# A change to a kernel

A Trainium2 kernel in Tile for eight cores. Each change is traced through the code before it is run; then its result is given, and at the end why.

## The kernel

This version passes the check below. Parts that the changes do not touch are left out, as marked.

~~~python
import numpy as np
import ml_dtypes
import concourse.bass as bass
import concourse.tile as tile
from concourse import mybir
BF = mybir.dt.bfloat16
F32 = mybir.dt.float32
FR = mybir.dt.float32r
ALU = mybir.AluOpType
AF = mybir.ActivationFunctionType
AX = mybir.AxisListType
L = 4
NE = 16
FF = 176
CAP = 640.0
LIFT = 0.0
TRIES = 1
DENSE_ = 0.0
ACT_SET = "natural_log_exp_and_others"
def input_shard_spec():
    ax = ("core_a", "core_b", "hbm")
    return {"L0_attn_x": (ax, None, None), "L0_c": (ax, None)}
class Buf:
    def __init__(self, make=None, tile=None, ready=0.0):
        self.make, self.t, self.ready = make, tile, ready
        self.writers, self.readers = [], []
        self.psum = False
    def __getitem__(self, k):
        return self.t[k]
class Op:
    __slots__ = ("eng", "cost", "fn", "deps", "users", "prio", "nleft", "ready", "end", "bufs", "table", "idx", "bias", "psum", "inner", "wc")
class Planner:
    LAT = 0.17
    SAME = {"PE": 0.0, "DVE": 0.07, "ACT": 0.06, "POOL": 0.06}
    SWITCH = 1.3
    SLACK, FILL, START, DENSE = 0.1, 0.27, 4.0, DENSE_
    def __init__(self, nbanks):
        self.ops, self.done = [], {}
        self.free = {"PE": 0.0, "DVE": 0.0, "ACT": 0.0, "POOL": 0.0}
        self.banks = [0.0] * nbanks
        self.table = None
        self.lift = 0.0
        self.filler = None
        self.cols = []
    def op(self, eng, cost, fn, r=(), w=(), pw=(), after=(), table=None, bias=0.0, wc=None):
        o = Op()
        o.eng, o.cost, o.fn, o.table, o.bias = eng, cost, fn, table, bias + self.lift
        deps = set(after)
        ready = 0.0
        for b in r:
            deps.update(b.writers)
            ready = max(ready, b.ready)
        for b in w:
            deps.update(b.writers)
            deps.update(b.readers)
        for b in r:
            b.readers.append(o)
        for b in list(w) + list(pw):
            b.writers.append(o)
        o.deps, o.ready = deps, ready
        o.wc = cost / 0.00053 if wc is None else wc
        o.bufs = list(dict.fromkeys(list(r) + list(w) + list(pw)))
        o.end = None
        o.idx = len(self.ops)
        self.ops.append(o)
        return o
    def _plan(self, ops, noise):
        nleft = [len(o.inner) for o in ops]
        ready = [o.ready for o in ops]
        end = [0.0] * len(ops)
        free = dict(self.free)
        banks = list(self.banks)
        table = self.table
# ... lines 74 to 83 left out
        order = []
        while len(order) < len(ops):
# ... lines 86 to 121 left out
            if e == "PE" and self.filler:
# ... lines 123 to 129 left out
                if st > self.START and sum(c for _, c in cols) < self.DENSE:
                    fill += 1
                    if st - t < self.FILL:
                        st = t + self.FILL
                    cols.append((st, 512))
                cols.append((st + o.cost, o.wc))
            end[i] = free[e] = st + o.cost
            order.append((i, fill))
            for b in o.bufs:
                left[b] -= 1
                if b.psum and left[b] == 0:
                    banks[bank[b]] = end[i] + self.LAT
            for u in o.users:
                nleft[u] -= 1
                ready[u] = max(ready[u], end[i] + (self.SAME[e] if ops[u].eng == e else self.LAT))
                if nleft[u] == 0:
                    avail[ops[u].eng].append(u)
        return max(end), order, bank, end, free, banks, table, cols
    def run(self, tries=1):
        ops, self.ops = self.ops, []
        pos = {o: i for i, o in enumerate(ops)}
        for o in ops:
            o.users = []
            o.psum = [b for b in o.bufs if b.psum]
        for o in ops:
            o.inner = [d for d in o.deps if d.end is None]
            for d in o.inner:
                d.users.append(pos[o])
            for d in o.deps:
                if d.end is not None:
                    o.ready = max(o.ready, d.end + (self.SAME[o.eng] if d.eng == o.eng else self.LAT))
        for o in reversed(ops):
            o.prio = o.cost + max([ops[u].prio + (self.SAME[o.eng] if ops[u].eng == o.eng else self.LAT) for u in o.users], default=0.0)
        rng = np.random.default_rng(1)
        best, noise = None, np.ones(len(ops))
        for t in range(tries):
            cur = noise if t == 0 else noise * np.exp(0.03 * rng.standard_normal(len(ops)) * (rng.random(len(ops)) < 0.3))
            r = self._plan(ops, cur)
            if r is not None and (best is None or r[0] <= best[0]):
                best, noise = r, cur
        assert best is not None, "no operation can run"
        _, order, bank, end, self.free, self.banks, self.table, self.cols = best
        for i, fill in order:
            o = ops[i]
            o.end = end[i]
            for _ in range(fill):
                self.filler()
            for b in o.bufs:
                if b.t is None and (b.make is not None):
                    b.t = b.make(bank[b]) if b.psum else b.make()
            o.fn()
        return best[0]
def _constants():
    p = np.arange(128)
    ident = np.eye(128)
# ... lines 185 to 200 left out
    return np.concatenate(cols, axis=1).astype(ml_dtypes.bfloat16), off
def kernel(tc, ins, outs):
    nc = tc.nc
    out = outs[0]
    V, S, T, G = nc.vector, nc.scalar, nc.tensor, nc.gpsimd
    pid = nc.sync.partition_id()
    I = {k.replace("L0_", ""): v for k, v in ins.items()}
    cnp, coff = _constants()
    cdram = nc.inline_tensor(cnp, name="consts")
    rm = (np.arange(8)[None, :] < np.arange(8)[:, None]).astype(np.float32)
    rdram = nc.inline_tensor(rm, name="rankmask")
    s3 = np.zeros((3, 512), np.float32)
    s3[0, :256] = 1.0
    s3[1, 256:] = 1.0
    s3[2, :] = 1.0
    sdram = nc.inline_tensor(s3.astype(ml_dtypes.bfloat16), name="halves")
    from contextlib import ExitStack
    with ExitStack() as es:
        P = lambda name, bufs, **k: es.enter_context(tc.tile_pool(name=name, bufs=bufs, **k))
        cp = P("const", 1)
        wp = P("work", 2)
        sp = P("small", 4)
        ps = P("psum", 1, space=bass.MemoryType.PSUM)
        pl = Planner(7)
        warm = cp.tile([128, 512], BF, name="warm")
        V.memset(warm[:], 1.0)
        sink = ps.tile([128, 512], F32, tag="sink", name="sink")
        pl.filler = lambda: T.matmul(sink[:], lhsT=warm[:, 0:128], rhs=warm[:], start=True, stop=True)
        op = pl.op
        A = lambda n, b=0: 0.09 + 0.00078 * n + (0.09 if b else 0)
        D = lambda n: 0.07 + 0.00104 * n
        Q = lambda n: 0.07 + 0.00052 * n
        M = lambda n: 0.00053 * n
        def psb(name, dt=F32, cols=512):
            b = Buf(make=lambda bank: ps.tile([128, cols], dt, tag="b%d" % bank, name=name))
            b.psum = True
            return b
        def wbuf(shape, dt, tag, bufs=2):
            return Buf(make=lambda: wp.tile(shape, dt, tag=tag, name=tag, bufs=bufs))
        def cbuf(shape, dt, name, ready=0.0):
            return Buf(tile=cp.tile(shape, dt, name=name), ready=ready)
# ... lines 242 to 247 left out
        CT = cbuf([128, cnp.shape[1]], BF, "consts_sb", 3.2)
        nc.sync.dma_start(out=CT[:], in_=cdram[:, :])
        sel3 = cbuf([3, 512], BF, "sel3", 4.0)
        b3 = cbuf([3, L * 128], BF, "b3", 4.5)
# ... lines 252 to 254 left out
        QN = ["attn_Wq", "attn_Wk", "attn_Wv", "attn_Wo"]
# ... lines 256 to 282 left out
        nc.sync.dma_start(out=rows[:, 0, :], in_=I["attn_g2"][L - 1:L, :].to_broadcast([128, 128]))
        nc.sync.dma_start(out=rows[:, 1, :], in_=I["attn_be2"][L - 1:L, :].to_broadcast([128, 128]))
        nc.sync.dma_start(out=rows[:, 2, :], in_=I["attn_gf"][:].unsqueeze(0).to_broadcast([128, 128]))
        nc.sync.dma_start(out=rows[:, 3, :], in_=I["attn_bef"][:].unsqueeze(0).to_broadcast([128, 128]))
        xN2 = cbuf([128, 2, 2, 128], BF, "xN2", 22.0)
        nc.sync.dma_start(out=xN2[:], in_=I["attn_x"][0, :, :].rearrange("(s p j) d -> p s j d", s=2, j=2))
        rw = cbuf([128, NE], BF, "rw", 22.0)
        rb = cbuf([1, NE], BF, "rb", 22.0)
        nc.sync.dma_start(out=rw[:], in_=I["ffn_router_w"][:, :])
        nc.sync.dma_start(out=rb[:], in_=I["ffn_router_b"][:].unsqueeze(0))
        rmask = cbuf([128, 8], F32, "rmask", 22.0)
        nc.sync.dma_start(out=rmask[:], in_=rdram[bass.ds(pid, 1), :].to_broadcast([128, 8]))
        gA = cbuf([128, 17, 128], BF, "gA", 40.0)
        uA = cbuf([128, 17, 128], BF, "uA", 40.0)
        gB = cbuf([128, 18, 64], BF, "gB", 40.0)
        uB = cbuf([128, 18, 64], BF, "uB", 40.0)
        dA = cbuf([128, 17, 128], BF, "dA", 40.0)
        dB = cbuf([128, 9, 128], BF, "dB", 40.0)
        C = lambda n: CT[:, coff[n][0]:coff[n][1]]
        ident, keep, neg, hm, kvm, upper, ones, lower = (C(n) for n in ("ident", "keep", "neg", "hm", "kvm", "upper", "ones", "lower"))
        keep8 = keep.unsqueeze(1).to_broadcast([128, 8, 64])
        neg8 = neg.unsqueeze(1).to_broadcast([128, 8, 64])
        mhalf = cbuf([128, 4], F32, "mhalf")
        V.memset(mhalf[:], -0.5)
# ... lines 307 to 310 left out
        hmf = cbuf([128, 4], F32, "hmf")
        op("POOL", 0.2, lambda: G.tensor_copy(out=hmf[:], in_=hm), [CT], [hmf])
        epr = cbuf([1, 32], F32, "epr")
        G.memset(epr[:], 1e-6)
# ... lines 315 to 317 left out
        for s in range(2):
            op("POOL", 0.6, lambda s=s: G.memset(V18[s][:], 0.0), [], [V18[s]], bias=-500.0)
            op("POOL", 0.2, lambda s=s: (G.memset(V18[s][0:64, :, :, 0, 8:9], 1.0), G.memset(V18[s][64:128, :, :, 1, 8:9], 1.0)), [], [V18[s]], bias=-500.0)
        V9 = []
        for s in range(2):
            V9.append([])
            for i in range(2):
                t = cbuf([128, 2, 16, 9], BF, "v9_%d%d" % (s, i))
                op("POOL", 0.35, lambda t=t: G.memset(t[:], 1.0), [], [t], bias=-500.0 - 100 * i)
                V9[s].append(t)
        def expert_zero():
            G.memset(gB[:, :, 48:64], 0.0)
            G.memset(gB[:, 17, 0:48], 0.0)
            G.memset(uB[:, :, 48:64], 0.0)
            G.memset(uB[:, 17, 0:48], 0.0)
            G.memset(dB[32:64, :, :], 0.0)
            G.memset(dB[96:128, :, :], 0.0)
            G.memset(dB[64:96, 8, :], 0.0)
        zero = op("POOL", 4.0, expert_zero, [], [gB, uB, dB], bias=-1000.0)
        zero.ready = 15.0
        def expert_loads():
            for (a, b, w, sw) in ((gA, gB, "ffn_w_gate", "ffn_sw_gate"), (uA, uB, "ffn_w_up", "ffn_sw_up")):
                nc.sync.dma_start(out=a[:, 0:16, :], in_=I[w][:, :, 0:128].rearrange("e d f -> d e f"))
                nc.sync.dma_start(out=b[:, 0:16, 0:48], in_=I[w][:, :, 128:176].rearrange("e d f -> d e f"))
                nc.sync.dma_start(out=a[:, 16, :], in_=I[sw][:, 0:128])
                nc.sync.dma_start(out=b[:, 16, 0:48], in_=I[sw][:, 128:176])
            nc.sync.dma_start(out=dA[:, 0:16, :], in_=I["ffn_w_down"][:, 0:128, :].rearrange("e f d -> f e d"))
            wdB = I["ffn_w_down"][:, 128:176, :].rearrange("(i two) f d -> two f i d", two=2)
            nc.sync.dma_start(out=dB[0:48, 0:8, :], in_=wdB[0])
            nc.sync.dma_start(out=dB[64:112, 0:8, :], in_=wdB[1])
            nc.sync.dma_start(out=dA[:, 16, :], in_=I["ffn_sw_down"][0:128, :])
            nc.sync.dma_start(out=dB[0:48, 8, :], in_=I["ffn_sw_down"][128:176, :])
        def stats(src, view, first=None):
            mk = lambda shape, tag: Buf(make=lambda: sp.tile(shape, F32, tag=tag, name=tag, bufs=10))
            st, mv, ve, rs = [mk([128, 6], "st") for _ in range(2)], mk([128, 2, 2], "mv"), mk([128, 2], "ve"), mk([128, 2], "rs")
            for j in range(2):
                op("DVE", 0.2, lambda j=j: V.bn_stats(out=st[j][:], in_=view(src)[:, j, :]), [src], [st[j]])
            for j in range(2):
                op("DVE", 0.075, lambda j=j: V.bn_aggr(out=mv[:, j, :], in_=st[j][:]), [st[j]], pw=[mv])
            op("DVE", 0.07, lambda: V.tensor_scalar(out=ve[:], in0=mv[:, :, 1], scalar1=1e-5, scalar2=None, op0=ALU.add), [mv], [ve])
            op("POOL", 0.67, lambda: G.tensor_tensor(out=rs[:], in0=ve[:], in1=mhalf[:, 0:2], op=ALU.pow), [ve], [rs])
            return mv, rs
        def ln_T(src, view, scale, shift, cb, name):
            mv, rs = stats(src, view)
            zt = psb("zt")
            for j in range(2):
                z = wbuf([128, 128], F32, "z", 8)
                op("DVE", 0.27, lambda j=j, z=z: V.tensor_scalar(out=z[:], in0=view(src)[:, j, :], scalar1=mv[:, j, 0:1], scalar2=rs[:, j:j + 1],
                                                            op0=ALU.subtract, op1=ALU.mult), [src, mv, rs], [z])
                op("PE", 0.14, lambda j=j, z=z: T.transpose(zt[:, 128 * j:128 * j + 128], z[:], idf[:]), [z, idf], [zt], wc=128)
            xT = wbuf([128, 256], FR, name, 4)
            op("ACT", A(256, 1), lambda: S.activation(out=xT[:], in_=zt[:, 0:256], func=AF.Identity, scale=scale(), bias=shift()), [zt, cb], [xT])
            return xT
# ... lines 371 to 374 left out
        op("DVE", 0.07, lambda: V.tensor_copy(out=cf[:, 0:1], in_=cT[:]), [cT], [cf])
        op("ACT", 0.1, lambda: S.activation(out=cf[:, 1:2], in_=cf[:, 0:1], func=AF.Tanh, scale=0.5), [cf], [cf])
        op("DVE", 0.07, lambda: V.scalar_tensor_tensor(out=cf[:, 2:3], in0=cf[:, 1:2], scalar=1.0, in1=cf[:, 0:1], op0=ALU.add, op1=ALU.mult), [cf], [cf])
        op("DVE", 0.14, lambda: V.tensor_scalar(out=sc[:], in0=cf[:, 2:3].to_broadcast([128, 128]), scalar1=0.5, scalar2=None, op0=ALU.mult), [cf], [sc])
        def mod_mm():
            for i in range(2):
                T.matmul(mcp[:, i:i + 1], lhsT=wmod[:, 128 * i:128 * i + 128], rhs=sc[:, 0:1], start=(i == 0), stop=(i == 1))
        op("PE", 0.1, mod_mm, [wmod, sc], [mcp])
        def mod_ev():
            V.tensor_copy(out=mcol[:, 0:1], in_=mcp[:, 0:1])
            V.tensor_scalar(out=mcol[:, 1:2], in0=mcp[:, 1:2], scalar1=1.0, scalar2=None, op0=ALU.add)
        op("DVE", 0.2, mod_ev, [mcp], [mcol])
        op("DVE", 0.14, lambda: V.tensor_copy(out=idf[:], in_=ident), [CT], [idf])
        op("DVE", 0.14, lambda: V.tensor_copy(out=idr[:], in_=ident), [CT], [idr])
        X = [ln_T(xN, lambda b, s=s: b[:, 2 * s:2 * s + 2, :], lambda: mcol[:, 1:2], lambda: mcol[:, 0:1], mcol, "xT%d" % s) for s in range(2)]
# ... lines 390 to 393 left out
        op("POOL", 0.6, lambda: G.tensor_copy(out=w1[0][:], in_=w1b0[:]), [w1b0], [w1[0]])
        for l in range(1, L):
            for i in range(4):
                op("POOL", 0.25, lambda i=i, l=l: G.tensor_copy(out=wqr[l][i][:], in_=wqbr[:, i, l - 1, :]), [wqbr], [wqr[l][i]], bias=-1000.0)
            op("POOL", 0.6, lambda l=l: G.tensor_copy(out=w1[l][:], in_=w1br[:, l - 1, :]), [w1br], [w1[l]], bias=-1000.0)
# ... lines 399 to 401 left out
        op("DVE", 0.12, lambda: V.tensor_copy(out=cols[:], in_=pv[:, 0:32]), [pv], [cols])
        col = lambda i, l: (lambda: cols[:, 4 * i + l:4 * i + l + 1])
        def v2(t):
            return t[:, 0:256].rearrange("p (j d) -> p j d", d=128)
        b1c = lambda l, f: cols[:, 16 + 4 * l + f:16 + 4 * l + f + 1]
        def qkv(l, s, prev, eload):
# ... lines 408 to 411 left out
            op("PE", M(512), lambda: T.matmul(pq[:], lhsT=b3[:, lw], rhs=sel3[:], start=True, stop=False), [b3, sel3], [pq], after=prev, wc=12)
            def mm():
                T.matmul(pq[:, 0:256], lhsT=wqr[l][0][:], rhs=xT[:], start=False, stop=False)
                T.matmul(pq[:, 256:512], lhsT=wqr[l][1][:], rhs=xT[:], start=False, stop=True)
# ... lines 416 to 423 left out
                op("DVE", D(256), lambda c=c: V.scalar_tensor_tensor(out=f[:, c], in0=e[:, c], scalar=1.0, in1=pq[:, c], op0=ALU.min, op1=ALU.max), [pq], [fb], pw=[f], after=[ee[-1]])
# ... lines 425 to 428 left out
            def mmv():
                T.matmul(pv_[:, 0:256], lhsT=ones[0:1, :], rhs=brow[0:1, 0, lw].unsqueeze(1).to_broadcast([1, 2, 128]), start=True, stop=False)
                for j in range(2):
                    T.matmul(pv_[:, 128 * j:128 * j + 128], lhsT=xT[:, 128 * j:128 * j + 128], rhs=wqr[l][2][:], start=False, stop=(j == 1))
# ... lines 433 to 440 left out
                op("POOL", 0.45, lambda i=i, rr=rr: G.tensor_copy(out=v18[rr, :, :, i, 0:8], in_=v9[rr, :, :, 0:8]), [v9], pw=[v18], after=prev18[s])
            qx = wbuf([128, 4, 256], BF, "qx%d" % s, 1)
            def mk(h):
                o, i, m = qx[:, h, :], f[:, 0:256], hm[:, h:h + 1]
                if h >= 2:
                    S.activation(out=o, in_=i, func=AF.Copy, scale=hmf[:, h:h + 1])
                else:
                    V.tensor_scalar(out=o, in0=i, scalar1=m, scalar2=None, op0=ALU.mult)
# ... lines 449 to 452 left out
            def tr():
                for j in range(2):
                    T.transpose(pk[:, 128 * j:128 * j + 128], f[:, 256 + 128 * j:256 + 128 * j + 128], ident)
# ... lines 456 to 460 left out
        def scores(s, d):
            Ss = []
            f, qx = d["f"], d["qx"]
            for g in range(4):
                pscore = psb("pscore")
                rg = slice(32 * g, 32 * g + 32)
                act = g >= 3
                def mm(pscore=pscore, rg=rg, act=act, g=g):
                    for jj in range(2):
                        for ab in range(2):
                            t0 = 128 * jj + 64 * ab
                            T.matmul(pscore[64 * ab:64 * ab + 64, 256 * jj:256 * jj + 256].rearrange("p (h t) -> p h t", h=4),
                                     lhsT=f[rg, 256 + t0:256 + t0 + 64], rhs=qx[rg, :, t0:t0 + 64],
                                     start=(jj == 0), stop=(not act and jj == 1), tile_position=(32 * g, 64 * ab),
                                     skip_group_check=True)
                    if act:
                        T.matmul(pscore[:], lhsT=ident, rhs=neg8, start=False, stop=True, skip_group_check=True)
# ... lines 478 to 483 left out
                    op("DVE", D(512), lambda Sg=Sg, pr=pr: V.tensor_tensor(out=Sg[:], in0=pr(), in1=keep8, op=ALU.mult), [pscore], [Sg])
# ... lines 485 to 501 left out
                def emit(part=part):
                    for n, (o, rr, m) in part:
                        d = D_[m // 2]
                        T.matmul(pstate[:, o:o + 144], lhsT=d["kN"][rr, m % 2, :], rhs=d["v9"][rr, m % 2, :, :].rearrange("p h e -> p (h e)"),
                                 start=(n == first), stop=(n == last), skip_group_check=True)
# ... lines 507 to 510 left out
            op("DVE", D(144 * (c1 - c0)), lambda: V.tensor_tensor(
                out=t[:], in0=pstate[:, 0:144 * (c1 - c0)].rearrange("p (c e) -> p c e", e=144),
                in1=kvm.unsqueeze(1).to_broadcast([128, c1 - c0, 144]), op=ALU.mult), [pstate], [t])
# ... lines 514 to 519 left out
            def eps():
                T.matmul(o9()[:, :, :, 8], lhsT=onr[:], rhs=epr[:], start=True, stop=False, skip_group_check=True)
            op("PE", 0.1, eps, [onr, epr], [po], after=Ss[0].writers, wc=0)
            def intra(g):
                for h in range(4 * g, 4 * g + 4):
                    for jj in range(2):
                        T.matmul(po[64 * jj:64 * jj + 64, 18 * h:18 * h + 18], lhsT=Ss[g][:, 4 * jj + h % 4, :],
                                 rhs=v18[:, jj, h, :, :].rearrange("p b e -> p (b e)"),
                                 start=False, stop=False, skip_group_check=True)
# ... lines 529 to 532 left out
            def inter():
                for ab in range(2):
                    for jj in range(2):
                        c = 4 * s + 2 * jj + ab
                        pj = slice(64 * jj, 64 * jj + 64)
                        t0 = 128 * jj + 64 * ab
                        if c:
                            t, i = stt[c]
                            T.matmul(o9()[pj, :, ab, :], lhsT=d["f"][:, t0:t0 + 64], rhs=t[:, i, :].rearrange("p (h e) -> p h e", e=9),
                                     start=False, stop=(ab == 1), skip_group_check=True)
# ... lines 543 to 548 left out
                op("DVE", 0.2, lambda ab=ab, at=at: V.tensor_tensor(out=at[:], in0=o9()[:, :, ab, 0:8],
                                                                    in1=den[:, :, ab].unsqueeze(2).to_broadcast([128, 16, 8]), op=ALU.mult), [po, den], [at])
# ... lines 551 to 554 left out
        def project(l, s, attT, d, den):
# ... lines 556 to 558 left out
            def res():
                T.matmul(pr_[:, 0:256], lhsT=ones[0:1, :], rhs=brow[0:1, 1, lw].unsqueeze(1).to_broadcast([1, 2, 128]), start=True, stop=False)
                for j in range(2):
                    jc = slice(128 * j, 128 * j + 128)
                    T.matmul(pr_[:, jc], lhsT=xT[:, jc], rhs=idr[:], start=False, stop=False)
            op("PE", 0.5, res, [xT, brow], [pr_], after=den.writers, wc=256)
            def mm():
                for j in range(2):
                    jc = slice(128 * j, 128 * j + 128)
                    T.matmul(pr_[:, jc], lhsT=attT[:, j, :, :].rearrange("p b q -> p (b q)"), rhs=wqr[l][3][:], start=False, stop=(j == 1))
# ... lines 569 to 571 left out
        def ffn(l, s, x1, den, gload):
# ... lines 573 to 578 left out
            py = psb("py")
            gts = [wbuf([128, 2, 256], BF, "gt%d%d" % (s, f)) for f in range(2)]
            for fp in range(2):
                def mm(fp=fp):
                    for i in range(2):
                        f = 2 * fp + i
                        T.matmul(phs[fp][:, 256 * i:256 * i + 256], lhsT=w1[l][:, 128 * f:128 * f + 128], rhs=x1[:], start=(i == 0), stop=(i == 1),
                                 skip_group_check=True)
                op("PE", M(512), mm, [x1, w1[l]], [phs[fp]])
            def res():
                T.matmul(py[:, 0:256], lhsT=ones[0:1, :], rhs=brow[0:1, 2, lw].unsqueeze(1).to_broadcast([1, 2, 128]), start=True, stop=False)
                for j in range(2):
                    T.matmul(py[:, 128 * j:128 * j + 128], lhsT=cut(x1, j), rhs=idr[:], start=False, stop=False)
# ... lines 592 to 597 left out
                def mm2(fp=fp):
                    for i in range(2):
                        for j in range(2):
                            T.matmul(py[:, 128 * j:128 * j + 128], lhsT=cut(gts[fp][:, i, :], j), rhs=w2[l][:, 2 * fp + i, :], start=False,
                                     stop=(fp == 1 and i == 1 and j == 1))
# ... lines 603 to 607 left out
        pys = None
        def both(fn):
            r = []
            for s in range(2):
                pl.lift = LIFT * (1 - s)
                r.append(fn(s))
            pl.lift = 0.0
            return r
        tdum = cbuf([1, 2], F32, "tdum")
        op("DVE", 0.05, lambda: V.memset(tdum[:], 0.0), [], [tdum])
        def preload(table, func, after):
            return op("ACT", 0.1, lambda: S.activation(out=tdum[:, 1:2], in_=tdum[:, 0:1], func=func), [tdum], after=after, table=table)
        for l in range(L):
# ... lines 621 to 623 left out
            SS = both(lambda s: scores(s, Dd[s]))
# ... lines 625 to 633 left out
            if l < L - 1:
                X = both(lambda s: ln_T(pys[s], v2, col(2, l), col(3, l), cols, "xT%d" % s))
# ... lines 636 to 641 left out
        for i, m in enumerate((0, 3)):
            ab = wbuf([128, 128], F32, "ab%d" % i, 1)
            sg = wbuf([128, 128], F32, "sg%d" % i, 1)
            op("ACT", 0.2, lambda ab=ab, m=m: S.activation(out=ab[:], in_=modr[:, m, :], func=AF.Abs), [modr], [ab])
            def fix(ab=ab, sg=sg, m=m, i=i):
                G.tensor_scalar(out=ab[:], in0=ab[:], scalar1=0.25, scalar2=2.0, op0=ALU.max, op1=ALU.mult)
                G.tensor_scalar(out=sg[:], in0=modr[:, m, :], scalar1=0.0, scalar2=-0.5, op0=ALU.is_ge, op1=ALU.add)
                G.tensor_tensor(out=gab[:, i, :], in0=ab[:], in1=sg[:], op=ALU.mult)
# ... lines 650 to 654 left out
        op("POOL", 0.4, lambda: G.tensor_tensor(out=gaA[:], in0=gab[:, 0, :], in1=rows[:, 2, :], op=ALU.mult), [gab, rows], [gaA])
        op("POOL", 0.4, lambda: G.tensor_tensor(out=gaB[:], in0=gab[:, 0, :], in1=rows[:, 3, :], op=ALU.mult), [gab, rows], [gaB])
        op("POOL", 1.1, lambda: G.tensor_tensor(out=xb[:], in0=xN2[:].rearrange("p s j d -> p (s j) d"),
                                                in1=gaB[:].unsqueeze(1).to_broadcast([128, 4, 128]), op=ALU.add), [xN2, gaB], [xb])
        op("POOL", 0.4, lambda: G.tensor_scalar(out=cb1[:], in0=modr[:, 2, :], scalar1=1.0, scalar2=None, op0=ALU.add), [modr], [cb1])
# ... lines 660 to 664 left out
        hhT = cbuf([128, 512], BF, "hhT")
        hlT = cbuf([128, 512], BF, "hlT")
        def ln_N(src, view, dst, scale, sbuf, shift, hbuf):
            mv, rs = stats(src, view)
            for j in range(2):
                t = wbuf([128, 128], F32, "z", 8)
                op("DVE", 0.21, lambda j=j, t=t: V.scalar_tensor_tensor(out=t[:], in0=view(src)[:, j, :], scalar=mv[:, j, 0:1], in1=scale(), op0=ALU.subtract, op1=ALU.mult), [src, mv, sbuf], [t])
                op("DVE", 0.21, lambda j=j, t=t: V.scalar_tensor_tensor(out=dst[:, j, :], in0=t[:], scalar=rs[:, j:j + 1], in1=shift(j), op0=ALU.mult, op1=ALU.add), [t, rs, hbuf], pw=[dst])
# ... lines 673 to 678 left out
            op("DVE", D(256), lambda s=s: V.tensor_tensor(out=hl[s][:], in0=h2[s][:], in1=hh[s][:], op=ALU.subtract), [h2[s], hh[s]], [hl[s]])
            for src, dst, e in ((hh[s], hhT, "ACT"), (hl[s], hlT, "DVE")):
                pt = psb("pt", BF, 512)
                def tr(pt=pt, src=src):
                    for j in range(2):
                        T.transpose(pt[:, 128 * j:128 * j + 128], src[:, j, :], ident)
# ... lines 685 to 688 left out
        def rmm():
            T.matmul(plg[:, 0:64], lhsT=ones[0:1, :], rhs=rb[0:1, :].unsqueeze(1).to_broadcast([1, 4, 16]), start=True, stop=False)
            for j in range(4):
                jc = slice(128 * j, 128 * j + 128)
                T.matmul(plg[:, 16 * j:16 * j + 16], lhsT=hhT[:, jc], rhs=rw[:], start=False, stop=False)
                T.matmul(plg[:, 16 * j:16 * j + 16], lhsT=hlT[:, jc], rhs=rw[:], start=False, stop=(j == 3))
        op("PE", 0.6, rmm, [hhT, hlT, rb, rw], [plg])
        mx = cbuf([128, 4, 8], F32, "mx")
        def mxs():
            for j in range(4):
                V.max(out=mx[:, j, :], in_=plg[:, 16 * j:16 * j + 16])
# ... lines 700 to 702 left out
        op("DVE", 0.15, lambda: V.tensor_tensor(out=selb[:], in0=lg4(), in1=mx[:, :, 1:2].to_broadcast([128, 4, 16]), op=ALU.is_ge), [plg, mx], [selb])
# ... lines 704 to 706 left out
        def cmm():
            T.matmul(pc3(0, 5), lhsT=upper, rhs=bc(0, 5), start=True, stop=False, skip_group_check=True)
            T.matmul(pc3(0, 2), lhsT=upper, rhs=bc(1, 2), start=False, stop=False, skip_group_check=True)
            T.matmul(pc3(2, 5), lhsT=lower, rhs=bc(0, 3), start=False, stop=False, skip_group_check=True)
            T.matmul(pc3(2, 5), lhsT=ones, rhs=bc(1, 3), start=False, stop=False, skip_group_check=True)
            for i in (2, 3):
                T.matmul(pc3(2, 4), lhsT=upper, rhs=bc(i, 2), start=False, stop=False, skip_group_check=True)
                T.matmul(pc3(4, 5), lhsT=ones, rhs=bc(i, 1), start=False, stop=False, skip_group_check=True)
            for i in (0, 2):
                T.matmul(pc3(i + 1, i + 2), lhsT=ident, rhs=bc(i, 1), start=False, stop=(i == 2), skip_group_check=True)
        op("PE", 0.9, cmm, [selb], [pc])
        cnt = cbuf([128, 5, 16], F32, "cnt")
        op("DVE", 0.15, lambda: V.tensor_copy(out=cnt[:], in_=pc3(0, 5)), [pc], [cnt])
        lg = cbuf([128, 4, 16], F32, "lg")
        op("DVE", 0.15, lambda: V.tensor_tensor(out=lg[:], in0=lg4(), in1=mx[:, :, 0:1].to_broadcast([128, 4, 16]), op=ALU.subtract), [plg, mx], [lg])
        ex = cbuf([128, 4, 16], F32, "ex")
        op("ACT", 0.15, lambda: S.activation(out=ex[:], in_=lg[:], func=AF.Exp), [lg], [ex], table="exp")
        wgt = cbuf([128, 4, 16], F32, "wgt")
        zs = cbuf([128, 3, 4], F32, "zs")
        def wts():
            V.tensor_tensor(out=wgt[:], in0=ex[:], in1=selb[:], op=ALU.mult)
            V.tensor_reduce(out=zs[:, 0, :], in_=ex[:], axis=AX.X, op=ALU.add)
            V.tensor_reduce(out=zs[:, 1, :], in_=wgt[:], axis=AX.X, op=ALU.add)
            V.scalar_tensor_tensor(out=zs[:, 2, :], in0=zs[:, 0, :], scalar=1e-9, in1=zs[:, 1, :], op0=ALU.mult, op1=ALU.add)
            V.reciprocal(out=zs[:, 2, :], in_=zs[:, 2, :])
            V.tensor_tensor(out=wgt[:], in0=wgt[:], in1=zs[:, 2, :].unsqueeze(2).to_broadcast([128, 4, 16]), op=ALU.mult)
        op("DVE", 1.0, wts, [ex, selb], [zs, wgt])
        ET = mybir.EngineType
        engs = {ET.PE, ET.DVE, ET.Activation, ET.Pool}
        with tc.manual_schedule(engines=engs):
            pl.run(TRIES)
        expert_loads()
        call = cbuf([128, 8, 16], F32, "call")
        with tc.collective(replica_groups=[list(range(8))], shared_outs=[call[:]], sems=1) as cc:
            (recv,) = cc.sems
            inc = cc.remote_dma_broadcast_einops(call[:], cnt[:, 4, :], remote_sem=recv, repeat="R p f -> S p R f")
            cc.wait_inc(recv, inc, acquire=[call[:]])
        call.ready = max(pl.free.values()) + 3.0
        cm = cbuf([128, 8, 16], F32, "cm")
        base = cbuf([128, 16], F32, "base")
        pos = cbuf([128, 4, 16], F32, "pos")
        wb = cbuf([128, 4, 16], BF, "wb")
        def poss():
            V.tensor_tensor(out=cm[:], in0=call[:], in1=rmask[:].unsqueeze(2).to_broadcast([128, 8, 16]), op=ALU.mult)
            V.tensor_reduce(out=base[:], in_=cm[:].rearrange("p r e -> p e r"), axis=AX.X, op=ALU.add)
            V.tensor_tensor(out=pos[:], in0=cnt[:, 0:4, :], in1=base[:].unsqueeze(1).to_broadcast([128, 4, 16]), op=ALU.add)
            V.scalar_tensor_tensor(out=wb[:], in0=pos[:], scalar=CAP, in1=wgt[:], op0=ALU.is_lt, op1=ALU.mult)
        op("DVE", 0.8, poss, [call, cnt, wgt], [cm, base, pos, wb])
        yT = psb("yT")
        ndown = [0]
        order = [16] + list(range(16))
        units = []
        sgs = {}
        def gate(key, lhsT):
            pg = psb("pg")
            sgt = cbuf([128, 512], BF, "sg_%s%d" % key)
            op("PE", M(512), lambda: T.matmul(pg[:], lhsT=lhsT(), rhs=hhT[:], start=True, stop=True), [hhT, gA, gB], [pg])
            op("ACT", A(512), lambda: S.activation(out=sgt[:], in_=pg[:], func=AF.Silu), [pg], [sgt], table="silu")
            sgs[key] = sgt
        total = 17 * 1 + 9
        def down(h, K, lhsT):
            def mm():
                T.matmul(yT[:], lhsT=lhsT(), rhs=h[0:K, :], start=(ndown[0] == 0), stop=(ndown[0] == total - 1), skip_group_check=True)
                ndown[0] += 1
            op("PE", M(512), mm, [h, dA, dB], [yT])
        def xw_of(e, pool):
            pw = psb("pw")
            def mm():
                for j in range(4):
                    T.matmul(pw[:, 128 * j:128 * j + 128], lhsT=wb[:, j, e:e + 1].to_broadcast([128, 128]), rhs=ident,
                             start=(j == 0), stop=(j == 3))
            op("PE", M(512), mm, [wb], [pw])
            xw = wbuf([128, 512], BF, "xw", 6)
            if pool:
                ws = wbuf([128, 512], BF, "ws", 4)
                op("ACT", A(512), lambda: S.copy(out=ws[:], in_=pw[:]), [pw], [ws])
                op("POOL", 1.1, lambda: G.tensor_tensor(out=xw[:], in0=ws[:], in1=hhT[:], op=ALU.mult), [ws, hhT], [xw])
            else:
                op("DVE", D(512), lambda: V.tensor_tensor(out=xw[:], in0=pw[:], in1=hhT[:], op=ALU.mult), [pw, hhT], [xw])
            return xw
        def up(K, mms, key, rd):
            pu = psb("pu")
            op("PE", M(512), lambda: [T.matmul(pu[a:b, :], lhsT=lt(), rhs=x[:], start=True, stop=True) for a, b, lt, x in mms], rd, [pu])
            h = wbuf([128, 512], BF, "h", 6)
            sgt = sgs[key]
            op("DVE", D(512), lambda: V.tensor_tensor(out=h[0:K, :], in0=pu[0:K, :], in1=sgt[0:K, :], op=ALU.mult), [pu, sgt], [h])
            return h
        for e in order:
            gate(("a", e), lambda e=e: gA[:, e, :])
            if e % 2 == 0:
                gate(("b", e // 2), lambda e=e: gB[:, e:e + 2, :].rearrange("p a f -> p (a f)"))
        for i in (8, 0, 1, 2, 3, 4, 5, 6, 7):
            ee = (2 * i, 2 * i + 1) if i < 8 else (16,)
            xws = [hhT if e == 16 else xw_of(e, e % 3 != 0) for e in ee]
            for e, xw in zip(ee, xws):
                h = up(128, [(0, 128, lambda e=e: uA[:, e, :], xw)], ("a", e), [uA, xw])
                down(h, 128, lambda e=e: dA[:, e, :])
            K = 64 * len(ee)
            h = up(K, [(64 * n, 64 * n + 64, lambda n=n, i=i: uB[:, 2 * i + n, :], xw) for n, xw in enumerate(xws)], ("b", i), [uB] + xws)
            down(h, K, lambda i=i, K=K: dB[0:K, i, :])
        gbc = cbuf([128, 1], F32, "gbc")
        pgb = psb("pgb")
        op("PE", 0.2, lambda: T.transpose(pgb[:, 0:128], gab[:, 1, :], idf[:]), [gab, idf], [pgb])
        op("ACT", 0.1, lambda: S.copy(out=gbc[:], in_=pgb[:, 0:1]), [pgb], [gbc])
        resT = cbuf([128, 512], F32, "resT")
        mine = cbuf([128, 512], BF, "mine")
        for s in range(2):
            res = cbuf([128, 2, 128], F32, "res%d" % s)
            g2 = lambda: gab[:, 1, :].unsqueeze(1).to_broadcast([128, 2, 128])
            def rs_(s=s, res=res):
                G.tensor_tensor(out=res[:], in0=h2[s][:], in1=g2(), op=ALU.mult)
                G.tensor_tensor(out=res[:], in0=res[:], in1=x2[s][:], op=ALU.add)
            op("POOL", 1.3, rs_, [h2[s], x2[s], gab], [res], bias=5.0)
            prs = psb("prs")
            def trs(s=s, res=res, prs=prs):
                for j in range(2):
                    T.transpose(prs[:, 128 * j:128 * j + 128], res[:, j, :], idf[:])
            op("PE", 0.4, trs, [res], [prs])
            op("ACT", A(256), lambda s=s, prs=prs: S.copy(out=resT[:, 256 * s:256 * s + 256], in_=prs[:, 0:256]), [prs], [resT])
        for s in range(2):
            sl = slice(256 * s, 256 * s + 256)
            oT = wbuf([128, 256], BF, "oT")
            op("DVE", D(256), lambda oT=oT, sl=sl: V.scalar_tensor_tensor(out=oT[:], in0=yT[:, sl], scalar=gbc[:], in1=resT[:, sl], op0=ALU.mult, op1=ALU.add), [yT, gbc, resT], [oT])
            pot = psb("pot", BF, 256)
            def tro(oT=oT, pot=pot):
                for j in range(2):
                    T.transpose(pot[:, 128 * j:128 * j + 128], oT[:, 128 * j:128 * j + 128], ident)
            op("PE", 0.2, tro, [oT], [pot])
            op("ACT", A(256), lambda pot=pot, sl=sl: S.copy(out=mine[:, sl], in_=pot[:]), [pot], [mine])
        with tc.manual_schedule(engines=engs):
            pl.run()
        every = cp.tile([128, 8, 512], BF, name="every")
        with tc.collective(replica_groups=[list(range(8))], shared_outs=[every[:]], sems=1) as cc:
            (recv,) = cc.sems
            inc = cc.remote_dma_broadcast_einops(every[:], mine[:], remote_sem=recv, repeat="R p f -> S p R f")
            cc.wait_inc(recv, inc, acquire=[every[:]])
        for r in range(8):
            eng = nc.sync if r % 2 else nc.scalar
            eng.dma_start(out=out[r, :, :].rearrange("(s p j) d -> p s (j d)", s=2, j=2),
                          in_=every[:, r, :].rearrange("p (s f) -> p s f", s=2))
~~~

## The check

Each version is built for the chip and then run in the instruction-level simulator with its race detector on. The run must end, and the outputs must be finite and agree with the reference within bounds. A version can fail by a data race, a semaphore race, a deadlock, NaN or inf, wrong values, a read of memory that it has not written, or a refusal by the build. The simulator fills memory that was never written with NaN and refuses most reads of bytes that still belong to an earlier tile. Tile gives a tile its slot at its first write; tiles of one tag take their slots in the order in which the code first writes them, while other ready work may be reordered; a deadlock over slots is found when the kernel is built. The race detector takes semaphore waits and drains, with what follows from them, as order. Queue order serves between TensorE's matmuls and transposes, except in the row-tile case below; on another engine it does not order a compute instruction's write after an earlier compute instruction's read, whatever the distance. It also counts as data races, when nothing orders them, two engines on one PSUM bank and 32-partition quadrant, reads included; two matmuls from different row tiles of one tiling mode into one bank and quadrant; and two Pool instructions in which different Q7 cores both read or both write the same 16 partitions, the cores being counted from each operand's start partition. A wait on an engine's compute instruction covers its earlier compute instructions. Most reads of SBUF or PSUM bytes last written under another tensor's name are refused, padding included.

## Change 1, to the kernel above

~~~diff
--- before.py
+++ after.py
@@ -28,22 +28,23 @@
     def __getitem__(self, k):
         return self.t[k]
 class Op:
-    __slots__ = ("eng", "cost", "fn", "deps", "users", "prio", "nleft", "ready", "end", "bufs", "table", "idx", "bias", "psum", "inner", "wc")
+    __slots__ = ("eng", "cost", "fn", "deps", "users", "prio", "nleft", "ready", "end", "bufs", "table", "idx", "bias", "psum", "inner", "wc", "lag")
 class Planner:
     LAT = 0.17
-    SAME = {"PE": 0.0, "DVE": 0.07, "ACT": 0.06, "POOL": 0.06}
+    SAME = {"PE": 0.0, "DVE": 0.07, "ACT": 0.06, "POOL": 0.06, "SP": 0.0}
     SWITCH = 1.3
     SLACK, FILL, START, DENSE = 0.1, 0.27, 4.0, DENSE_
     def __init__(self, nbanks):
         self.ops, self.done = [], {}
-        self.free = {"PE": 0.0, "DVE": 0.0, "ACT": 0.0, "POOL": 0.0}
+        self.free = {"PE": 0.0, "DVE": 0.0, "ACT": 0.0, "POOL": 0.0, "SP": 0.0}
         self.banks = [0.0] * nbanks
         self.table = None
         self.lift = 0.0
         self.filler = None
         self.cols = []
-    def op(self, eng, cost, fn, r=(), w=(), pw=(), after=(), table=None, bias=0.0, wc=None):
+    def op(self, eng, cost, fn, r=(), w=(), pw=(), after=(), table=None, bias=0.0, wc=None, lag=0.0):
         o = Op()
+        o.lag = lag
         o.eng, o.cost, o.fn, o.table, o.bias = eng, cost, fn, table, bias + self.lift
         deps = set(after)
         ready = 0.0
@@ -141,7 +142,7 @@
                     banks[bank[b]] = end[i] + self.LAT
             for u in o.users:
                 nleft[u] -= 1
-                ready[u] = max(ready[u], end[i] + (self.SAME[e] if ops[u].eng == e else self.LAT))
+                ready[u] = max(ready[u], end[i] + o.lag + (self.SAME[e] if ops[u].eng == e else self.LAT))
                 if nleft[u] == 0:
                     avail[ops[u].eng].append(u)
         return max(end), order, bank, end, free, banks, table, cols
@@ -159,7 +160,7 @@
                 if d.end is not None:
                     o.ready = max(o.ready, d.end + (self.SAME[o.eng] if d.eng == o.eng else self.LAT))
         for o in reversed(ops):
-            o.prio = o.cost + max([ops[u].prio + (self.SAME[o.eng] if ops[u].eng == o.eng else self.LAT) for u in o.users], default=0.0)
+            o.prio = o.cost + o.lag + max([ops[u].prio + (self.SAME[o.eng] if ops[u].eng == o.eng else self.LAT) for u in o.users], default=0.0)
         rng = np.random.default_rng(1)
         best, noise = None, np.ones(len(ops))
         for t in range(tries):
@@ -214,6 +215,7 @@
     s3[1, 256:] = 1.0
     s3[2, :] = 1.0
     sdram = nc.inline_tensor(s3.astype(ml_dtypes.bfloat16), name="halves")
+    seldram = nc.inline_tensor(np.repeat(np.eye(16), 48, axis=1).astype(ml_dtypes.bfloat16), name="slots")
     from contextlib import ExitStack
     with ExitStack() as es:
         P = lambda name, bufs, **k: es.enter_context(tc.tile_pool(name=name, bufs=bufs, **k))
@@ -294,10 +296,12 @@
         nc.sync.dma_start(out=rmask[:], in_=rdram[bass.ds(pid, 1), :].to_broadcast([128, 8]))
         gA = cbuf([128, 17, 128], BF, "gA", 40.0)
         uA = cbuf([128, 17, 128], BF, "uA", 40.0)
-        gB = cbuf([128, 18, 64], BF, "gB", 40.0)
-        uB = cbuf([128, 18, 64], BF, "uB", 40.0)
+        gB = cbuf([128, 816], BF, "gB", 40.0)
+        uB = cbuf([128, 816], BF, "uB", 40.0)
         dA = cbuf([128, 17, 128], BF, "dA", 40.0)
-        dB = cbuf([128, 9, 128], BF, "dB", 40.0)
+        dB = cbuf([128, 7, 128], BF, "dB", 40.0)
+        selB = cbuf([16, 768], BF, "selB", 40.0)
+        nc.sync.dma_start(out=selB[:], in_=seldram[:, :])
         C = lambda n: CT[:, coff[n][0]:coff[n][1]]
         ident, keep, neg, hm, kvm, upper, ones, lower = (C(n) for n in ("ident", "keep", "neg", "hm", "kvm", "upper", "ones", "lower"))
         keep8 = keep.unsqueeze(1).to_broadcast([128, 8, 64])
@@ -325,28 +329,24 @@
                 t = cbuf([128, 2, 16, 9], BF, "v9_%d%d" % (s, i))
                 op("POOL", 0.35, lambda t=t: G.memset(t[:], 1.0), [], [t], bias=-500.0 - 100 * i)
                 V9[s].append(t)
-        def expert_zero():
-            G.memset(gB[:, :, 48:64], 0.0)
-            G.memset(gB[:, 17, 0:48], 0.0)
-            G.memset(uB[:, :, 48:64], 0.0)
-            G.memset(uB[:, 17, 0:48], 0.0)
-            G.memset(dB[32:64, :, :], 0.0)
-            G.memset(dB[96:128, :, :], 0.0)
-            G.memset(dB[64:96, 8, :], 0.0)
-        zero = op("POOL", 4.0, expert_zero, [], [gB, uB, dB], bias=-1000.0)
-        zero.ready = 15.0
         def expert_loads():
             for (a, b, w, sw) in ((gA, gB, "ffn_w_gate", "ffn_sw_gate"), (uA, uB, "ffn_w_up", "ffn_sw_up")):
                 nc.sync.dma_start(out=a[:, 0:16, :], in_=I[w][:, :, 0:128].rearrange("e d f -> d e f"))
-                nc.sync.dma_start(out=b[:, 0:16, 0:48], in_=I[w][:, :, 128:176].rearrange("e d f -> d e f"))
+                nc.sync.dma_start(out=b[:, 0:768].rearrange("p (e f) -> p e f", f=48), in_=I[w][:, :, 128:176].rearrange("e d f -> d e f"))
                 nc.sync.dma_start(out=a[:, 16, :], in_=I[sw][:, 0:128])
-                nc.sync.dma_start(out=b[:, 16, 0:48], in_=I[sw][:, 128:176])
+                nc.sync.dma_start(out=b[:, 768:816], in_=I[sw][:, 128:176])
             nc.sync.dma_start(out=dA[:, 0:16, :], in_=I["ffn_w_down"][:, 0:128, :].rearrange("e f d -> f e d"))
-            wdB = I["ffn_w_down"][:, 128:176, :].rearrange("(i two) f d -> two f i d", two=2)
-            nc.sync.dma_start(out=dB[0:48, 0:8, :], in_=wdB[0])
-            nc.sync.dma_start(out=dB[64:112, 0:8, :], in_=wdB[1])
             nc.sync.dma_start(out=dA[:, 16, :], in_=I["ffn_sw_down"][0:128, :])
-            nc.sync.dma_start(out=dB[0:48, 8, :], in_=I["ffn_sw_down"][128:176, :])
+            nc.sync.dma_start(out=dB[0:48, 6, :], in_=I["ffn_sw_down"][128:176, :])
+            dB2 = dB[:, 0:6, :].rearrange("p (a g) d -> p a g d", a=2)
+            wd2 = I["ffn_w_down"][:, :, :].rearrange("(a e) f d -> e f a d", a=2)
+            for e in range(8):
+                f = 0
+                while f < 48:
+                    g, p = divmod(48 * e + f, 128)
+                    n = min(48 - f, 128 - p)
+                    nc.sync.dma_start(out=dB2[p:p + n, :, g, :], in_=wd2[e, 128 + f:128 + f + n, :, :])
+                    f += n
         def stats(src, view, first=None):
             mk = lambda shape, tag: Buf(make=lambda: sp.tile(shape, F32, tag=tag, name=tag, bufs=10))
             st, mv, ve, rs = [mk([128, 6], "st") for _ in range(2)], mk([128, 2, 2], "mv"), mk([128, 2], "ve"), mk([128, 2], "rs")
@@ -731,17 +731,14 @@
             V.reciprocal(out=zs[:, 2, :], in_=zs[:, 2, :])
             V.tensor_tensor(out=wgt[:], in0=wgt[:], in1=zs[:, 2, :].unsqueeze(2).to_broadcast([128, 4, 16]), op=ALU.mult)
         op("DVE", 1.0, wts, [ex, selb], [zs, wgt])
-        ET = mybir.EngineType
-        engs = {ET.PE, ET.DVE, ET.Activation, ET.Pool}
-        with tc.manual_schedule(engines=engs):
-            pl.run(TRIES)
         expert_loads()
         call = cbuf([128, 8, 16], F32, "call")
-        with tc.collective(replica_groups=[list(range(8))], shared_outs=[call[:]], sems=1) as cc:
-            (recv,) = cc.sems
-            inc = cc.remote_dma_broadcast_einops(call[:], cnt[:, 4, :], remote_sem=recv, repeat="R p f -> S p R f")
-            cc.wait_inc(recv, inc, acquire=[call[:]])
-        call.ready = max(pl.free.values()) + 3.0
+        def exchange():
+            with tc.collective(replica_groups=[list(range(8))], shared_outs=[call[:]], sems=1) as cc:
+                (recv,) = cc.sems
+                inc = cc.remote_dma_broadcast_einops(call[:], cnt[:, 4, :], remote_sem=recv, repeat="R p f -> S p R f")
+                cc.wait_inc(recv, inc, acquire=[call[:]])
+        op("POOL", 1.5, exchange, [cnt], [call])
         cm = cbuf([128, 8, 16], F32, "cm")
         base = cbuf([128, 16], F32, "base")
         pos = cbuf([128, 4, 16], F32, "pos")
@@ -751,59 +748,52 @@
             V.tensor_reduce(out=base[:], in_=cm[:].rearrange("p r e -> p e r"), axis=AX.X, op=ALU.add)
             V.tensor_tensor(out=pos[:], in0=cnt[:, 0:4, :], in1=base[:].unsqueeze(1).to_broadcast([128, 4, 16]), op=ALU.add)
             V.scalar_tensor_tensor(out=wb[:], in0=pos[:], scalar=CAP, in1=wgt[:], op0=ALU.is_lt, op1=ALU.mult)
-        op("DVE", 0.8, poss, [call, cnt, wgt], [cm, base, pos, wb])
+        op("DVE", 1.0, poss, [call, cnt, wgt], [cm, base, pos, wb])
+        pwt = psb("pwt", BF, 512)
+        wT = cbuf([16, 512], BF, "wT")
+        def trw():
+            for j in range(4):
+                T.transpose(pwt[0:16, 128 * j:128 * j + 128], wb[:, j, :], ident)
+        op("PE", 0.2, trw, [wb], [pwt])
+        op("DVE", 0.4, lambda: V.tensor_copy(out=wT[:], in_=pwt[0:16, :]), [pwt], [wT])
+        wbc = [wbuf([128, 512], BF, "S%d%d" % (s, g), 1) for s in range(2) for g in range(4)]
+        wbc += [wbuf([128, 512], BF, "gt%d%d" % (s, f)) for s in range(2) for f in range(2) for _ in range(2)]
+        hs = [wbuf([128, 512], BF, t, n) for t, n in (("xT0", 4), ("xT1", 4), ("x10", 4), ("x11", 4), ("f0", 2), ("f1", 2), ("attT0", 2), ("attT1", 2)) for _ in range(n)]
+        for e in range(16):
+            op("SP", 0.4, lambda e=e: nc.sync.dma_start(out=wbc[e][:], in_=wT[e:e + 1, :].to_broadcast([128, 512])), [wT], [wbc[e]], lag=2.0, bias=-e)
         yT = psb("yT")
         ndown = [0]
-        order = [16] + list(range(16))
-        units = []
-        sgs = {}
-        def gate(key, lhsT):
+        total = 24
+        def unit(K, gate, up, dwn, weight, pool):
             pg = psb("pg")
-            sgt = cbuf([128, 512], BF, "sg_%s%d" % key)
-            op("PE", M(512), lambda: T.matmul(pg[:], lhsT=lhsT(), rhs=hhT[:], start=True, stop=True), [hhT, gA, gB], [pg])
-            op("ACT", A(512), lambda: S.activation(out=sgt[:], in_=pg[:], func=AF.Silu), [pg], [sgt], table="silu")
-            sgs[key] = sgt
-        total = 17 * 1 + 9
-        def down(h, K, lhsT):
+            sgt = wbuf([128, 512], BF, "sg", 6)
+            op("PE", M(512), lambda: T.matmul(pg[0:K, :], lhsT=gate(), rhs=hhT[:], start=True, stop=True), [hhT, gA, gB], [pg], bias=5.0)
+            op("ACT", A(512), lambda: S.activation(out=sgt[0:K, :], in_=pg[0:K, :], func=AF.Silu), [pg], [sgt], table="silu")
+            pu = psb("pu")
+            h = hs.pop()
+            op("PE", M(512), lambda: T.matmul(pu[0:K, :], lhsT=up(), rhs=hhT[:], start=True, stop=True), [hhT, uA, uB], [pu])
+            op("DVE", D(512), lambda: V.tensor_tensor(out=h[0:K, :], in0=pu[0:K, :], in1=sgt[0:K, :], op=ALU.mult), [pu, sgt], [h])
+            if isinstance(weight, int):
+                w = wbc[weight]
+                if pool:
+                    op("POOL", 1.1, lambda: G.tensor_tensor(out=h[:], in0=h[:], in1=w[:], op=ALU.mult), [w], [h])
+                else:
+                    op("DVE", 0.35, lambda: V.tensor_tensor(out=h[:], in0=h[:], in1=w[:], op=ALU.mult), [w], [h])
+            elif weight is not None:
+                pw = psb("pw")
+                op("PE", M(512), lambda: T.matmul(pw[:], lhsT=weight(), rhs=wT[:], start=True, stop=True), [wT, selB], [pw])
+                op("DVE", D(512), lambda: V.tensor_tensor(out=h[:], in0=pw[:], in1=h[:], op=ALU.mult), [pw], [h])
             def mm():
-                T.matmul(yT[:], lhsT=lhsT(), rhs=h[0:K, :], start=(ndown[0] == 0), stop=(ndown[0] == total - 1), skip_group_check=True)
+                T.matmul(yT[:], lhsT=dwn(), rhs=h[0:K, :], start=(ndown[0] == 0), stop=(ndown[0] == total - 1), skip_group_check=True)
                 ndown[0] += 1
             op("PE", M(512), mm, [h, dA, dB], [yT])
-        def xw_of(e, pool):
-            pw = psb("pw")
-            def mm():
-                for j in range(4):
-                    T.matmul(pw[:, 128 * j:128 * j + 128], lhsT=wb[:, j, e:e + 1].to_broadcast([128, 128]), rhs=ident,
-                             start=(j == 0), stop=(j == 3))
-            op("PE", M(512), mm, [wb], [pw])
-            xw = wbuf([128, 512], BF, "xw", 6)
-            if pool:
-                ws = wbuf([128, 512], BF, "ws", 4)
-                op("ACT", A(512), lambda: S.copy(out=ws[:], in_=pw[:]), [pw], [ws])
-                op("POOL", 1.1, lambda: G.tensor_tensor(out=xw[:], in0=ws[:], in1=hhT[:], op=ALU.mult), [ws, hhT], [xw])
-            else:
-                op("DVE", D(512), lambda: V.tensor_tensor(out=xw[:], in0=pw[:], in1=hhT[:], op=ALU.mult), [pw, hhT], [xw])
-            return xw
-        def up(K, mms, key, rd):
-            pu = psb("pu")
-            op("PE", M(512), lambda: [T.matmul(pu[a:b, :], lhsT=lt(), rhs=x[:], start=True, stop=True) for a, b, lt, x in mms], rd, [pu])
-            h = wbuf([128, 512], BF, "h", 6)
-            sgt = sgs[key]
-            op("DVE", D(512), lambda: V.tensor_tensor(out=h[0:K, :], in0=pu[0:K, :], in1=sgt[0:K, :], op=ALU.mult), [pu, sgt], [h])
-            return h
-        for e in order:
-            gate(("a", e), lambda e=e: gA[:, e, :])
-            if e % 2 == 0:
-                gate(("b", e // 2), lambda e=e: gB[:, e:e + 2, :].rearrange("p a f -> p (a f)"))
-        for i in (8, 0, 1, 2, 3, 4, 5, 6, 7):
-            ee = (2 * i, 2 * i + 1) if i < 8 else (16,)
-            xws = [hhT if e == 16 else xw_of(e, e % 3 != 0) for e in ee]
-            for e, xw in zip(ee, xws):
-                h = up(128, [(0, 128, lambda e=e: uA[:, e, :], xw)], ("a", e), [uA, xw])
-                down(h, 128, lambda e=e: dA[:, e, :])
-            K = 64 * len(ee)
-            h = up(K, [(64 * n, 64 * n + 64, lambda n=n, i=i: uB[:, 2 * i + n, :], xw) for n, xw in enumerate(xws)], ("b", i), [uB] + xws)
-            down(h, K, lambda i=i, K=K: dB[0:K, i, :])
+        unit(128, lambda: gA[:, 16, :], lambda: uA[:, 16, :], lambda: dA[:, 16, :], None, False)
+        unit(48, lambda: gB[:, 768:816], lambda: uB[:, 768:816], lambda: dB[0:48, 6, :], None, False)
+        for g in range(6):
+            c = slice(128 * g, 128 * g + 128)
+            unit(128, lambda c=c: gB[:, c], lambda c=c: uB[:, c], lambda g=g: dB[:, g, :], lambda c=c: selB[:, c], False)
+        for e in range(16):
+            unit(128, lambda e=e: gA[:, e, :], lambda e=e: uA[:, e, :], lambda e=e: dA[:, e, :], e, e % 3 == 1)
         gbc = cbuf([128, 1], F32, "gbc")
         pgb = psb("pgb")
         op("PE", 0.2, lambda: T.transpose(pgb[:, 0:128], gab[:, 1, :], idf[:]), [gab, idf], [pgb])
@@ -833,8 +823,9 @@
                     T.transpose(pot[:, 128 * j:128 * j + 128], oT[:, 128 * j:128 * j + 128], ident)
             op("PE", 0.2, tro, [oT], [pot])
             op("ACT", A(256), lambda pot=pot, sl=sl: S.copy(out=mine[:, sl], in_=pot[:]), [pot], [mine])
-        with tc.manual_schedule(engines=engs):
-            pl.run()
+        ET = mybir.EngineType
+        with tc.manual_schedule(engines={ET.PE, ET.DVE, ET.Activation, ET.Pool}):
+            pl.run(TRIES)
         every = cp.tile([128, 8, 512], BF, name="every")
         with tc.collective(replica_groups=[list(range(8))], shared_outs=[every[:]], sems=1) as cc:
             (recv,) = cc.sems
~~~

### Trace

1. Hunks, in diff order.
 - `Op` gains `lag`. The planner gains an engine `"SP"` in `SAME` and `free`, and `lag` enters ready times and priorities.
 - `seldram` is a [16, 768] DRAM constant; `selB` [16, 768] is loaded from it.
 - `gB`, `uB` become [128, 816] and `dB` becomes [128, 7, 128].
 - `expert_zero` goes; the loads are rewritten, with `dB2` and `wd2` views.
 - The first `pl.run` goes. `expert_loads()` and the count exchange move, the exchange becoming a POOL op.
 - New are `pwt`, `wT`, sixteen `wbc` tiles (tags `S..`, `gt..`) and 24 `hs` tiles (tags `xT0`, `xT1`, `x10`, `x11`, `f0`, `f1`, `attT0`, `attT1`).
 - `gate`, `down`, `xw_of` and `up` become `unit`. `sgt` moves from a named tile per key to `wbuf(..., "sg", 6)`, and the gate matmul has `bias=5.0`.
 - One `pl.run(TRIES)` stays, at the end.

2. Are the weight layouts consistent? Gate column 48e+f holds expert e, feature 128+f, for 768 columns, and 768:816 is shared. `np.repeat(np.eye(16), 48, axis=1)` puts a one in row e at those same columns. For `dB`, e=0 gives g=0, p=0, n=48. e=2 starts at 96: n=32 at p=96, g=0, then f=32 gives g=1, p=0, n=16. e=7 starts at 336: g=2, p=80, n=48. Eight experts fill 384 = 3·128 rows, and `a=2` places expert e+8 three groups later. Groups 0 to 5 are fully written, and group 6 is written on rows 0:48 and read as `dB[0:48, 6, :]`. Without the padding columns the removed memsets have nothing left to fill.

3. Is every down matmul counted? Units: 1 + 1 + 6 + 16 = 24, and `total = 24`. The first emitted has `start`, the 24th has `stop`. Each down op has `w=[yT]`, so the downs form a chain and the emission order is fixed.

4. Are new operands legal? `pwt[0:16, ...]` is a bf16 transpose of [128, 16], four blocks in one bank, unit step and even lengths. The copy to `wT` reads PSUM on VectorE. `pw` is [128, 512] from K=16, one bank. The weight multiply reads `pw` and SBUF `h`, one PSUM input only. The Pool multiply reads `h` and `w`, both SBUF. `wT[e:e+1, :].to_broadcast([128, 512])` is a DMA source repeated over partitions; the Trainium skill's DMA page lets a source repeat. These are sound as far as printed.

5. Who orders `h`? The product writes `h`; the weight op has `w=[h]`, hence depends on its writers; the down op reads `h`, hence depends on both. Tile adds the semaphores. `wbc[e]` is read through `[w]`, whose writer is the SP op. Ordered.

6. Can `wbc` and `hs` slots block? Their tags served layer tiles, whose readers precede `hhT` or `wT`. `hs` has exactly 24 tiles, spread so that no `h` reuses another `h`'s slot (4·4 + 4·2 = 24). The `gt` tags take two each. The original buffer counts of some of these tags are in omitted lines. Nothing printed makes a cycle here.

7. The exchange now stands inside the manual schedule as a POOL op with `[cnt]` read and `[call]` written. `poss` reads `call`, so it follows. Whether the builder takes a collective there is not visible.

8. Does `sg` with 6 slots suffice? Formerly `cbuf([128, 512], BF, "sg_%s%d" % key)` gave each gate its own memory, so any run-ahead was harmless. Now 24 tiles share 6 slots. Silu number 6 (from 0) needs the slot of `sg` 0, released only by the DVE product of unit 0, which needs `up` 0 on PE. A `Buf` carries no slot count; `bufs` sits inside the `make` lambda. `run` merely calls `b.make()` in planned order, and the dependencies name no earlier `sg`. Nothing printed limits the run-ahead.

9. How far do gates run ahead? A positive bias reads as urgency: background conversions carry -1000, and `bias=-e` orders the `wbc` DMAs by e. The prio of unit k falls by about M(512) = 0.27 per step of the down chain. A gate also counts its Silu (0.49) and latency. So gate k exceeds up 0 by roughly 5 + 0.5 - 0.27k, positive until about k = 20. Gates and ups both need only `hhT`, weights ready at 40.0 and one bank, so whenever a bank frees a gate tends to win. The choice lines of `_plan` are left out; the printed priorities favour many more than 6 gates before up 0.

10. Follow it. The engines PE, DVE, ACT and POOL keep the planned order. PE: gates 0, 1, 2, ... with at most 7 banks, then up 0 after about gate 20. Silu 0 to 5 take the six slots. Silu 6 waits for product 0. Pg 6 keeps its bank, and so do the gates behind it, as ACT is in order. PE runs until all banks hold undrained gates, at about gate 12, and stalls. Up 0 stands behind those gates on PE; product 0 waits for up 0; Silu 6 waits for product 0. That is a cycle over `sg` slots and PSUM banks, found when the kernel is built.

11. Could something break the cycle? Only up 0 placed before the gate that stalls. The bias 5.0 pulls the other way, and the planner's bank model assumes Silu 6 runs without a slot wait. Tile cannot reorder ACT or PE inside `manual_schedule`.

12. Weighing: layouts, counts and data order hold. The unseen points are the collective inside the schedule and the SBUF partition broadcast. The fault likely to be met first is the `sg` slot cycle, a deadlock at build. It rests on unseen choice lines, though the priorities make it likely.

Verdict before the run: it deadlocks (chance of passing: 30 in 100).

### Result

The version deadlocked.

~~~text
concourse.bass_interp.DeadlockException: Deadlock detected!
Tile sg_2158 (needed by I-2159, InstActivation from kernel.py::771) is waiting for a slot of tag 'sg' (without tag= or offset=, a tile's tag is its name) of pool 'work' (bufs=6); all of that tag's slots are held by sg_2111, sg_2118, sg_2134, sg_2136, sg_2140, sg_2152.
Tile pg_2164 (needed by I-2165, InstMatmult from kernel.py::770) is waiting for a slot of tag 'b3' of pool 'psum' (bufs=1); all of that tag's slots are held by pg_2121.
If the tiles on a line above must be live at the same time, raise bufs= for their tag or give some of them another tag.
Core 0, ins I-2163, InstActivation from kernel.py::771 deadlocked waiting for instruction I-2159, InstActivation from kernel.py::771 to start in instruction I-2163
Core 0, ins I-2167, InstActivation from kernel.py::771 deadlocked waiting for instruction I-2163, InstActivation from kernel.py::771 to start in instruction I-2167
Core 0, ins I-2169, InstMatmult from kernel.py::770 deadlocked waiting for instruction I-2165, InstMatmult from kernel.py::770 to start in instruction I-2169
Core 0, ins I-2173, InstMatmult from kernel.py::770 deadlocked waiting for instruction I-2169, InstMatmult from kernel.py::770 to start in instruction I-2173
Core 0, ins I-2183, InstActivation from kernel.py::771 deadlocked waiting for instruction I-2179, 
~~~

## Trying a fix

Steps 8 to 10 found it: `sg_2158`, needed by Silu I-2159, waits behind six held `sg` slots, while `pg_2164` waits for `b3`, held by `pg_2121`. The message is cut. The planner models no such slots, so each of the 24 units needs its own, as the old named tiles gave.

~~~diff
--- before.py
+++ after.py
@@ -767,5 +767,5 @@
         def unit(K, gate, up, dwn, weight, pool):
             pg = psb("pg")
-            sgt = wbuf([128, 512], BF, "sg", 6)
+            sgt = wbuf([128, 512], BF, "sg", 24)
             op("PE", M(512), lambda: T.matmul(pg[0:K, :], lhsT=gate(), rhs=hhT[:], start=True, stop=True), [hhT, gA, gB], [pg], bias=5.0)
             op("ACT", A(512), lambda: S.activation(out=sgt[0:K, :], in_=pg[0:K, :], func=AF.Silu), [pg], [sgt], table="silu")
~~~

With 24 slots for 24 tiles no Silu waits for a product, so ACT drains the gate banks and PE reaches the ups; the plan itself does not change. The tiles take 24 KiB per partition, against 26 KiB for the old named ones plus 16 KiB for `xw`, `ws` and `h`, so space should hold. What remains is a fault hidden so far: the collective inside the manual schedule, or the reused layer tags. Both look sound, but rest partly on left-out lines. Chance of passing: 77 in 100.

The patched version was refused by the build.

~~~text
AssertionError: AP partition dimension must have nonzero step
ant_traceback:   File "test.py", line 543, in test_kernel
_ret = kernel(tc, ins, outs)
File "kernel.py", line 828, in kernel
pl.run(TRIES)
File "kernel.py", line 181, in run
o.fn()
File "kernel.py", line 763, in <lambda>
op("SP", 0.4, lambda e=e: nc.sync.dma_start(out=wbc[e][:], in_=wT[e:e + 1, :].to_broadcast([128, 512])), [wT], [wbc[e]], lag=2.0, bias=-e)
I-2306:  SP DMACopy wait:S[DVE_88]>=305 wait:S[DMAHW3_88]>=112 out=[sym_ap(S00_2305)] in=[sym_ap(wT_277)] queue=qSPDynamicHW mode=Copy oob_is_err=True cce_op=AluOpType.bypass single_packet=False ant_dge_precooked=False  update:S[DMAHW3_88]+=16 layer=timed_kernel
~~~

### A second try, on top of the first

The run shows the build past the `sg` wait: that fault is gone, and one it hid now shows. The message names the SP copy I-2306 into `S00_2305` from `wT_277`, made by the `wbc` line that the change added. `wT` is an SBUF tile, so dim 0 of its access pattern is the partition dimension. `wT[e:e + 1, :]` has one partition, and `to_broadcast([128, 512])` stretches it to 128 with step 0, which the assertion forbids. Step 4 took that source as legal; a source may repeat, but not through an SBUF partition step of 0. The other `sync` broadcasts, for `rows` and `rmask`, read DRAM. A repair has to give the sixteen loads a DRAM source. Storing `wT` there once keeps the weights on DMA and off PE and the PSUM banks.

~~~diff
--- before.py
+++ after.py
@@ -221,4 +221,5 @@
         P = lambda name, bufs, **k: es.enter_context(tc.tile_pool(name=name, bufs=bufs, **k))
         cp = P("const", 1)
+        dp = P("dram", 1, space=bass.MemoryType.DRAM)
         wp = P("work", 2)
         sp = P("small", 4)
@@ -760,6 +761,8 @@
         wbc += [wbuf([128, 512], BF, "gt%d%d" % (s, f)) for s in range(2) for f in range(2) for _ in range(2)]
         hs = [wbuf([128, 512], BF, t, n) for t, n in (("xT0", 4), ("xT1", 4), ("x10", 4), ("x11", 4), ("f0", 2), ("f1", 2), ("attT0", 2), ("attT1", 2)) for _ in range(n)]
+        wD = Buf(tile=dp.tile([16, 512], BF, name="wD"))
+        op("SP", 0.4, lambda: nc.sync.dma_start(out=wD[:], in_=wT[:]), [wT], [wD], lag=2.0)
         for e in range(16):
-            op("SP", 0.4, lambda e=e: nc.sync.dma_start(out=wbc[e][:], in_=wT[e:e + 1, :].to_broadcast([128, 512])), [wT], [wbc[e]], lag=2.0, bias=-e)
+            op("SP", 0.4, lambda e=e: nc.sync.dma_start(out=wbc[e][:], in_=wD[e:e + 1, :].to_broadcast([128, 512])), [wD], [wbc[e]], lag=2.0, bias=-e)
         yT = psb("yT")
         ndown = [0]
~~~

Row `e` of `wD` repeated 128 times is a DRAM pattern like those of `rows` and `rmask`, so the assertion should not fire. All 16 rows are written before any is read: the planner orders the store first, and Tile makes each load wait for its completion. SBUF use stays the same. The risks are the DRAM pool, used nowhere else in the printed code, a changed plan, and faults further on in the merged schedule, which no run has yet reached. Chance of passing: 66 in 100.

The patched version passed the check.

The last run confirms both repairs together for the check; the patched version was not run on a chip. They cure the faults. `wD` gives up the direct SBUF copy for one store and a DRAM read per expert; 24 slots take 18 KiB per partition more than six. Try 1's "each of the 24 units needs its own" is too strong: six slots with gates held back would also serve. Try 2's "has to" is too strong as well: a matmul could spread the rows of the weights over the partitions, as the old `xw_of` did, at the price of PE time and PSUM banks. Try 2's "off PE" holds for the sixteen loads only: the six `selB` units still get their weights through matmuls into `pw`.

## Why change 1 failed

The deciding rule of the first fault, that a tile waits for a free slot of its tag, comes from the code and the message. Before the change, `cbuf([128, 512], BF, "sg_%s%d" % key)` gave every gate its own tile, so run-ahead cost nothing.

The second fault is separate. A DMA source may repeat, but the partition step of an SBUF operand must not be zero; this rule comes from the build's assertion. Before the change no printed DMA broadcast an SBUF row: the weights reached all partitions through `wb[:, j, e:e + 1].to_broadcast([128, 128])` in a matmul, where the zero step lies along the free dimension and dim 0 still walks the 128 partitions. In DRAM dim 0 is an address step like any other, so a row of `wD` may be read with step 0, as the rows of `rdram` are.

On a chip. The build stops while the instructions are being ordered, so no program exists and nothing reaches a chip.

The trace in hindsight. Steps 8 to 10 decided the first failure. Step 8 is too narrow in one point: a Silu needs any free slot of the tag, so not only the slot of `sg` 0 and product 0 would serve; the cycle stands all the same. Step 11 is too narrow in the same way: the up of any unit whose Silu holds a slot, placed early enough, would free one. The printed part of the message shows the slot wait, the bank wait and the gates and Silus queued behind them; that the ups stand behind those gates is the trace's inference, and the run past this point with 24 slots agrees with it. The figures "about gate 12" and "about gate 20" rest on the left-out choice lines of `_plan`.

Step 4 is wrong on one operand. It took the partition broadcast of `wT` as sound because a source may repeat, and the build refused it once the slots sufficed. Step 12 had named that broadcast as an unseen point. Recounted, 24 units, 4·4 + 4·2 = 24 `hs` tiles and 5 + 0.5 - 0.27k positive until about k = 20 hold. The pass of the patched version settles the doubt of step 7 about the collective, and that of step 6 about the reused tags, for this check.

To carry over. When per-key tiles become a rotating tag inside a hand-ordered schedule, check that whatever frees a slot is never placed, directly or through other waits, behind the instruction that waits for that slot. Keeping the number of live tiles within `bufs` is one way to ensure it. Look above all where a bias pulls the producers ahead of the consumers. And when a DMA source is broadcast, check whether the repeated dimension is an SBUF partition dimension.
